# A change to a kernel

A Trainium2 kernel in Tile for eight cores. Each change is traced through the code before it is run; then its result is given, and at the end why.

## The reference

~~~python
import numpy as np
import jax
import jax.numpy as jnp
def _softmax(x, axis=-1):
    return jax.nn.softmax(x, axis=axis)
def _gelu(x):
    return jax.nn.gelu(x, approximate=True)
def _silu(x):
    return jax.nn.silu(x)
def _sigmoid(x):
    return jax.nn.sigmoid(x)
def _layernorm(x, axis=-1, eps=1e-05):
    m = jnp.mean(x, axis=axis, keepdims=True)
    v = jnp.var(x, axis=axis, keepdims=True)
    return (x - m) / jnp.sqrt(v + eps)
def _scatter_add(tgt, idx, src, axis=0):
    return tgt.at[idx].add(src)
def _segment_sum(src, seg, n):
    return jax.ops.segment_sum(src, seg, n)
kernel_name = 'mk_seq_preln_d1_jaxref_r8_57d99f'
def setup_float32(seed: int=0):
    np.random.seed(seed)
    _w = jnp.asarray
    def _L0_attn_setup():
        import jax, jax.numpy as jnp
        import numpy as np
        D = 128
        HEAD_DIM = 64
        NHEADS = D // HEAD_DIM
        def _attention(x, wq_w, wq_b, wk_w, wk_b, wv_w, wv_b, wo_w, wo_b):
            B, S, _ = x.shape
            q = x @ wq_w.T + wq_b
            k = x @ wk_w.T + wk_b
            v = x @ wv_w.T + wv_b
            q = q.reshape(B, S, NHEADS, HEAD_DIM).transpose(0, 2, 1, 3)
            k = k.reshape(B, S, NHEADS, HEAD_DIM).transpose(0, 2, 1, 3)
            v = v.reshape(B, S, NHEADS, HEAD_DIM).transpose(0, 2, 1, 3)
            scale = jnp.sqrt(jnp.asarray(HEAD_DIM, dtype=x.dtype))
            logits = jnp.einsum('bhik,bhjk->bhij', q, k) / scale
            A = jax.nn.softmax(logits, axis=-1)
            preout = jnp.einsum('bhij,bhjd->bhid', A, v)
            preout = preout.transpose(0, 2, 1, 3).reshape(B, S, D)
            return preout @ wo_w.T + wo_b
        key = jax.random.key(0)
        ks = jax.random.split(key, 9)
        B, S = (4, 256)
        scale = 1.0 / np.sqrt(D)
        inp = {'x': jax.random.normal(ks[0], (B, S, D), dtype=jnp.float32)}
        names = ['wq', 'wk', 'wv', 'wo']
        for i, n in enumerate(names):
            inp[n + '_w'] = jax.random.normal(ks[1 + 2 * i], (D, D), dtype=jnp.float32) * scale
            inp[n + '_b'] = jax.random.normal(ks[2 + 2 * i], (D,), dtype=jnp.float32) * scale
        return inp
    _L0_attn_in = _L0_attn_setup()
    def _L0_ffn_setup():
        import jax, jax.numpy as jnp
        import numpy as np
        BLOCK = 16
        _GRID = jnp.array([0.0, 0.5, 1.0, 1.5, 2.0, 3.0, 4.0, 6.0], dtype=jnp.float32)
        _MID = jnp.array([0.25, 0.75, 1.25, 1.75, 2.5, 3.5, 5.0], dtype=jnp.float32)
        def fp4_quant_dequant(x):
            shape = x.shape
            xb = x.reshape(shape[:-1] + (shape[-1] // BLOCK, BLOCK))
            scale = jnp.max(jnp.abs(xb), axis=-1, keepdims=True) / 6.0
            scale = jnp.maximum(scale, jnp.float32(1e-12))
            xn = xb / scale
            idx = jnp.searchsorted(_MID, jnp.abs(xn))
            q = _GRID[idx] * jnp.sign(xn) * scale
            return q.reshape(shape)
        def fp4_linear(x, w):
            xq = fp4_quant_dequant(x)
            wq = fp4_quant_dequant(w)
            return jnp.einsum('bsk,nk->bsn', xq, wq)
        key = jax.random.key(0)
        k1, k2, k3, k4 = jax.random.split(key, 4)
        H, I = (128, 352)
        x = jax.random.normal(k1, (4, 512, H), dtype=jnp.float32)
        w_gate = jax.random.normal(k2, (I, H), dtype=jnp.float32) * 0.02
        w_up = jax.random.normal(k3, (I, H), dtype=jnp.float32) * 0.02
        w_down = jax.random.normal(k4, (H, I), dtype=jnp.float32) * 0.02
        return {'x': x, 'w_gate': w_gate, 'w_up': w_up, 'w_down': w_down}
    _L0_ffn_in = _L0_ffn_setup()
    _d = {'L0_attn_x': _L0_attn_in['x'], 'L0_attn_wq_w': _L0_attn_in['wq_w'], 'L0_attn_wq_b': _L0_attn_in['wq_b'], 'L0_attn_wk_w': _L0_attn_in['wk_w'], 'L0_attn_wk_b': _L0_attn_in['wk_b'], 'L0_attn_wv_w': _L0_attn_in['wv_w'], 'L0_attn_wv_b': _L0_attn_in['wv_b'], 'L0_attn_wo_w': _L0_attn_in['wo_w'], 'L0_attn_wo_b': _L0_attn_in['wo_b'], 'L0_ffn_w_gate': _L0_ffn_in['w_gate'], 'L0_ffn_w_up': _L0_ffn_in['w_up'], 'L0_ffn_w_down': _L0_ffn_in['w_down']}
    _x0 = _d['L0_attn_x']
    _d['L0_attn_x'] = jax.random.normal(jax.random.fold_in(jax.random.key(0), 1), (16, 512, 128), dtype=_x0.dtype)
    del _x0
    return _d
def reference_float32(L0_attn_x, L0_attn_wq_w, L0_attn_wq_b, L0_attn_wk_w, L0_attn_wk_b, L0_attn_wv_w, L0_attn_wv_b, L0_attn_wo_w, L0_attn_wo_b, L0_ffn_w_gate, L0_ffn_w_up, L0_ffn_w_down):
    def _L0_attn_ref(x, wq_w, wq_b, wk_w, wk_b, wv_w, wv_b, wo_w, wo_b):
        import jax, jax.numpy as jnp
        import numpy as np
        D = 128
        HEAD_DIM = 64
        NHEADS = D // HEAD_DIM
        def _attention(x, wq_w, wq_b, wk_w, wk_b, wv_w, wv_b, wo_w, wo_b):
            B, S, _ = x.shape
            q = x @ wq_w.T + wq_b
            k = x @ wk_w.T + wk_b
            v = x @ wv_w.T + wv_b
            q = q.reshape(B, S, NHEADS, HEAD_DIM).transpose(0, 2, 1, 3)
            k = k.reshape(B, S, NHEADS, HEAD_DIM).transpose(0, 2, 1, 3)
            v = v.reshape(B, S, NHEADS, HEAD_DIM).transpose(0, 2, 1, 3)
            scale = jnp.sqrt(jnp.asarray(HEAD_DIM, dtype=x.dtype))
            logits = jnp.einsum('bhik,bhjk->bhij', q, k) / scale
            A = jax.nn.softmax(logits, axis=-1)
            preout = jnp.einsum('bhij,bhjd->bhid', A, v)
            preout = preout.transpose(0, 2, 1, 3).reshape(B, S, D)
            return preout @ wo_w.T + wo_b
        return _attention(x, wq_w, wq_b, wk_w, wk_b, wv_w, wv_b, wo_w, wo_b)
    def _L0_ffn_ref(x, w_gate, w_up, w_down):
        import jax, jax.numpy as jnp
        import numpy as np
        BLOCK = 16
        _GRID = jnp.array([0.0, 0.5, 1.0, 1.5, 2.0, 3.0, 4.0, 6.0], dtype=jnp.float32)
        _MID = jnp.array([0.25, 0.75, 1.25, 1.75, 2.5, 3.5, 5.0], dtype=jnp.float32)
        def fp4_quant_dequant(x):
            shape = x.shape
            xb = x.reshape(shape[:-1] + (shape[-1] // BLOCK, BLOCK))
            scale = jnp.max(jnp.abs(xb), axis=-1, keepdims=True) / 6.0
            scale = jnp.maximum(scale, jnp.float32(1e-12))
            xn = xb / scale
            idx = jnp.searchsorted(_MID, jnp.abs(xn))
            q = _GRID[idx] * jnp.sign(xn) * scale
            return q.reshape(shape)
        def fp4_linear(x, w):
            xq = fp4_quant_dequant(x)
            wq = fp4_quant_dequant(w)
            return jnp.einsum('bsk,nk->bsn', xq, wq)
        gate = fp4_linear(x, w_gate)
        y = fp4_linear(x, w_up)
        h = jax.nn.silu(gate) * y
        return fp4_linear(h, w_down)
    x = L0_attn_x
    x = x + _L0_attn_ref(_layernorm(x, axis=-1), L0_attn_wq_w, L0_attn_wq_b, L0_attn_wk_w, L0_attn_wk_b, L0_attn_wv_w, L0_attn_wv_b, L0_attn_wo_w, L0_attn_wo_b)
    x = x + _L0_ffn_ref(_layernorm(x, axis=-1), L0_ffn_w_gate, L0_ffn_w_up, L0_ffn_w_down)
    return x
_drawn_inputs = setup_float32
def setup_float32(seed=0):
    import zlib
    import numpy as np
    out = dict(_drawn_inputs(seed))
    spreads = {}
    factors = {'L0_attn_wq_b': 5.414,
     'L0_attn_wk_b': 8.0,
     'L0_ffn_w_gate': 5.815,
     'L0_ffn_w_up': 5.686,
     'L0_ffn_w_down': 5.723}
    for name, (base, spread) in spreads.items():
        noise = np.random.default_rng([zlib.crc32(name.encode()), seed]).standard_normal(out[name].shape)
        drawn = base * np.exp(spread * noise) if base else spread * noise
        out[name] = jnp.asarray(drawn.astype(out[name].dtype))
    for name, factor in factors.items():
        out[name] = (out[name] * factor).astype(out[name].dtype)
    return out
def setup_inputs():
    return {k: jnp.asarray(v).astype(jnp.bfloat16) for k, v in setup_float32(0).items()}
def reference(**inputs):
    out = reference_float32(**{k: v.astype(jnp.float32) for k, v in inputs.items()})
    return jax.tree.map(lambda v: v.astype(jnp.bfloat16), out)
~~~

## The kernel

This version passes the check below.

~~~python
import concourse.tile as tile
import concourse.bass as bass
from concourse import mybir
F32, F16, BF16 = mybir.dt.float32, mybir.dt.float16, mybir.dt.bfloat16
A = mybir.AluOpType
AF = mybir.ActivationFunctionType
AX = mybir.AxisListType
CORES = ("core_a", "core_b", "hbm")
ONE_DOWN = 1.0 - 2.0**-12
def input_shard_spec():
    return {
        "L0_attn_x": (CORES, None, None),
        "L0_ffn_w_gate": (CORES, None),
        "L0_ffn_w_up": (CORES, None),
        "L0_ffn_w_down": (("core_a", "core_b"), "hbm"),
    }
def kernel(tc, ins, outs):
    nc = tc.nc
    x_in = ins["L0_attn_x"]
    out = outs[0]
    V, S, G, T = nc.vector, nc.scalar, nc.gpsimd, nc.tensor
    from contextlib import ExitStack
    ctx = ExitStack()
    with ctx:
        cst = ctx.enter_context(tc.sbuf_pool(name="cst", bufs=1))
        wk = ctx.enter_context(tc.sbuf_pool(name="wk", bufs=3))
        ps = ctx.enter_context(tc.psum_pool(name="ps", bufs=2))
        def pt(tag, shape, dt, name):
            return ps.tile(shape, dt, name=name, tag=tag)
        x_sb = cst.tile([128, 2, 4, 128], BF16, name="x_sb")
        w_sb = {n: cst.tile([128, 128], BF16, name=n + "_sb") for n in ("wq", "wk", "wv", "wo")}
        bq = cst.tile([128, 1], BF16, name="bq")
        bk = cst.tile([128, 1], BF16, name="bk")
        bo = cst.tile([128, 1], BF16, name="bo")
        bv = cst.tile([128, 1], BF16, name="bv")
        wf = cst.tile([128, 176], BF16, name="wf")
        G.memset(wf[:], 0.0)
        def load_x(b, eng):
            eng.dma_start(out=x_sb[:, b], in_=x_in[b].rearrange("(p t) f -> p t f", t=4))
        def load_b(t, n, eng):
            with nc.allow_non_contiguous_dma(reason="small bias"):
                eng.dma_start(out=t[:], in_=ins[f"L0_attn_{n}_b"][:].rearrange("(d o) -> d o", o=1))
        load_x(0, nc.sync)
        load_x(1, nc.scalar)
        for n, e in (("wq", nc.sync), ("wk", nc.scalar), ("wv", nc.sync), ("wo", nc.scalar)):
            e.dma_start(out=w_sb[n][:], in_=ins[f"L0_attn_{n}_w"][:, :])
        load_b(bq, "wq", nc.sync)
        load_b(bk, "wk", nc.scalar)
        nc.sync.dma_start(out=wf[0:44, 0:128], in_=ins["L0_ffn_w_gate"][:, :])
        nc.scalar.dma_start(out=wf[44:88, 0:128], in_=ins["L0_ffn_w_up"][:, :])
        nc.sync.dma_start(out=wf[96:128, :], in_=ins["L0_ffn_w_down"][:, :])
        load_b(bv, "wv", nc.sync)
        load_b(bo, "wo", nc.sync)
        idb = cst.tile([128, 128], BF16, name="idb")
        idh = cst.tile([128, 128], F16, name="idh")
        cen = cst.tile([128, 128], BF16, name="cen")
        mhalf = cst.tile([128, 8], F32, name="mhalf")
        qT = cst.tile([128, 2, 2, 512], F16, name="qT")
        kT = cst.tile([128, 2, 2, 512], F16, name="kT")
        va = cst.tile([128, 2, 4, 2, 65], F16, name="va")
        mcz = cst.tile([128, 4, 4, 128], F16, name="mcz")
        hq = cst.tile([128, 8, 384], BF16, name="hq")
        wfq = cst.tile([128, 192], F16, name="wfq")
        V.memset(mhalf[:], -0.5)
        V.memset(qT[64:128].rearrange("p a b f -> p (a b f)").bitcast(F32), 0.0)
        G.memset(idb[:], 0.0)
        G.affine_select(out=idb[:], in_=idb[:], compare_op=A.not_equal, fill=1.0, base=0, pattern=[[-1, 128]], channel_multiplier=1)
        V.tensor_copy(out=idh[:], in_=idb[:])
        G.memset(kT[64:128].rearrange("p a b f -> p (a b f)").bitcast(F32), 0.0)
        G.memset(kT[64:65].rearrange("p a b f -> p (a b f)"), 1.0)
        G.memset(va[:, :, :, :, 64:65], 1.0)
        V.memset(mcz[:].rearrange("p a b f -> p (a b f)").bitcast(F32), 0.0)
        G.memset(cen[:], -1.0 / 128)
        G.affine_select(out=cen[:], in_=cen[:], compare_op=A.not_equal, fill=127.0 / 128, base=0, pattern=[[-1, 128]], channel_multiplier=1)
        G.memset(wfq[:, 176:192], 0.0)
        G.memset(hq[:].rearrange("p i (c j) -> p i c j", c=2)[:, :, :, 176:192], 0.0)
        bqs = cst.tile([128, 1], F32, name="bqs")
        bkf = cst.tile([128, 1], F32, name="bkf")
        bvf = cst.tile([128, 1], F32, name="bvf")
        bob = cst.tile([128, 128], BF16, name="bob")
        xn = cst.tile([128, 2, 4, 128], F16, name="xn")
        st = cst.tile([128, 8, 6], F32, name="st")
        mv = cst.tile([128, 8, 2], F32, name="mv")
        rs1 = cst.tile([128, 8], F32, name="rs1")
        def ln_stats(b):
            for t in range(4):
                i = b * 4 + t
                V.bn_stats(out=st[:, i, :], in_=x_sb[:, b, t, :])
                V.bn_aggr(out=mv[:, i, :], in_=st[:, i, :])
            sl = slice(b * 4, b * 4 + 4)
            V.tensor_scalar(out=rs1[:, sl], in0=mv[:, sl, 1], scalar1=1e-5, scalar2=None, op0=A.add)
            G.tensor_tensor(out=rs1[:, sl], in0=rs1[:, sl], in1=mhalf[:, sl], op=A.pow)
        def ln_norm(b):
            for t in range(4):
                i = b * 4 + t
                V.tensor_scalar(out=xn[:, b, t, :], in0=x_sb[:, b, t, :], scalar1=mv[:, i, 0:1], scalar2=rs1[:, i:i + 1],
                                op0=A.subtract, op1=A.mult)
        wT = {}
        def w_trans(n):
            p = pt("m", [128, 128], BF16, "p_wt")
            T.transpose(p[:], w_sb[n][:], idb[:])
            wT[n] = cst.tile([128, 128], BF16, name=n + "T")
            S.copy(out=wT[n][:], in_=p[:])
        xT = cst.tile([128, 2, 512], BF16, name="xT")
        xnT = cst.tile([128, 2, 512], F16, name="xnT")
        def x_trans(b):
            p = pt("m", [128, 4, 128], BF16, "p_xT")
            for t in range(4):
                T.transpose(p[:, t, :], x_sb[:, b, t, :], idb[:])
            S.copy(out=xT[:, b, :], in_=p[:].rearrange("p t f -> p (t f)"))
        def xn_trans(b):
            p = pt("m", [128, 4, 128], F16, "p_xnT")
            for t in range(4):
                T.transpose(p[:, t, :], xn[:, b, t, :], idh[:])
            V.tensor_copy(out=xnT[:, b, :], in_=p[:].rearrange("p t f -> p (t f)"))
        def qk(b):
            pq = pt("X", [128, 512], F32, "p_q")
            T.matmul(pq[:], lhsT=wT["wq"][:], rhs=xnT[:, b, :], start=True, stop=True)
            pk = pt("X", [128, 512], F32, "p_k")
            T.matmul(pk[:], lhsT=wT["wk"][:], rhs=xnT[:, b, :], start=True, stop=True)
            for h in range(2):
                hs = slice(h * 64, h * 64 + 64)
                S.activation(out=qT[0:64, b, h, :], in_=pq[hs, :], func=AF.Identity, scale=0.125, bias=bqs[hs, :])
                if b == 0:
                    V.tensor_scalar(out=kT[0:64, b, h, :], in0=pk[hs, :], scalar1=bkf[hs, :], scalar2=None, op0=A.add)
                else:
                    S.activation(out=kT[0:64, b, h, :], in_=pk[hs, :], func=AF.Identity, bias=bkf[hs, :])
        def vproj(b):
            pv = pt("o", [128, 4, 2, 64], F32, "p_v")
            for t in range(4):
                T.matmul(pv[:, t].rearrange("p h d -> p (h d)"), lhsT=xnT[:, b, t * 128:(t + 1) * 128], rhs=wT["wv"][:], start=True, stop=True)
            S.copy(out=va[:, b, :, :, 0:64], in_=pv[:])
        on = cst.tile([128, 2, 4, 128], F16, name="on")
        exs = {}
        state = {}
        def att_max(u):
            b, h = divmod(u, 2)
            for t in range(4):
                pl = pt("L", [128, 512], F32, "pl")
                T.matmul(pl[:], lhsT=qT[:, b, h, t * 128:(t + 1) * 128], rhs=kT[:, b, h, :], start=True, stop=True)
                V.tensor_reduce(out=mcz[:, u, t, 64:65], in_=pl[:], axis=AX.X, op=A.max, negate=True)
        def att_row(u):
            b, h = divmod(u, 2)
            pr = pt("m", [128, 512], F16, "p_mr")
            for t in range(4):
                T.transpose(pr[:, t * 128:(t + 1) * 128], mcz[:, u, t, :], idh[:])
            V.tensor_copy(out=qT[64:65, b, h, :], in_=pr[64:65, :])
        def att_exp(u):
            b, h = divmod(u, 2)
            ex = wk.tile([128, 4, 512], F16, name="ex")
            exs[u] = ex
            for t in range(4):
                pe = pt("X", [128, 512], F32, "pe")
                T.matmul(pe[:], lhsT=kT[:, b, h, t * 128:(t + 1) * 128], rhs=qT[:, b, h, :], start=True, stop=True)
                state["exp"] = S.activation(out=ex[:, t, :], in_=pe[:], func=AF.Exp)
        def att_out(u):
            b, h = divmod(u, 2)
            ex = exs[u]
            po = pt("o", [128, 4, 65], F32, "p_o")
            for t in range(4):
                for j in range(4):
                    T.matmul(po[:, t, :], lhsT=ex[:, j, t * 128:(t + 1) * 128], rhs=va[:, b, j, h, :], start=(j == 0), stop=(j == 3))
            ri = wk.tile([128, 4, 1], F32, name="ri")
            V.reciprocal(out=ri[:], in_=po[:, :, 64:65])
            V.tensor_tensor(out=on[:, b, :, h * 64:h * 64 + 64], in0=po[:, :, 0:64], in1=ri[:].broadcast_to([128, 4, 64]), op=A.mult)
        wr = cst.tile([128, 8, 184], F16, name="wr")
        wsend = cst.tile([128, 184], F16, name="wsend")
        wdC = cst.tile([128, 4, 32], F16, name="wdC")
        def quant_w():
            v = wf[:].rearrange("p (b k) -> p b k", k=16)
            am = wk.tile([128, 11, 1], F32, name="amw")
            V.tensor_reduce(out=am[:, :, 0], in_=v, axis=AX.X, op=A.max, apply_absolute_value=True)
            s = wk.tile([128, 11, 1], F32, name="sw")
            V.tensor_scalar(out=s[:], in0=am[:], scalar1=1.0 / 6, scalar2=1e-12, op0=A.mult, op1=A.max)
            iv = wk.tile([128, 11, 1], F32, name="ivw")
            V.reciprocal(out=iv[:], in_=s[:])
            xv = wk.tile([128, 176], F32, name="xvw")
            V.scalar_tensor_tensor(out=xv[:].rearrange("p (b k) -> p b k", k=16), in0=v, scalar=ONE_DOWN,
                                   in1=iv[:].broadcast_to([128, 11, 16]), op0=A.mult, op1=A.mult)
            fp4_round(xv[:], 176, s[:].broadcast_to([128, 11, 16]), wfq[:, 0:176].rearrange("p (b k) -> p b k", k=16), "w")
            p = pt("m", [128, 3, 128], F16, "p_w")
            T.transpose(p[:, 0, :], wfq[:, 0:128], idh[:])
            T.transpose(p[0:64, 1, :], wfq[:, 128:192], idh[:])
            T.transpose(p[64:128, 1, :], wfq[:, 0:64], idh[:])
            T.transpose(p[:, 2, :], wfq[:, 64:192], idh[:])
            V.tensor_copy(out=wsend[:, 0:88], in_=p[:, 0, 0:88])
            V.tensor_copy(out=wsend[:, 88:184].rearrange("p (a n) -> p a n", a=3), in_=p[:, :, 96:128])
        def send_w():
            with tc.collective(replica_groups=[list(range(8))], shared_outs=[wr[:]], sems=1) as cc:
                (recv,) = cc.sems
                inc = cc.remote_dma_broadcast_einops(wr[:], wsend[:], remote_sem=recv, repeat="R p f -> S p R f")
                cc.wait_inc(recv, 16, acquire=[wr[:]])
            G.tensor_copy(out=wdC[0:64], in_=wr[0:64, 0::2, 120:152])
            G.tensor_copy(out=wdC[64:128], in_=wr[64:128, 1::2, 120:152])
        def fp4_round(xnv, n, s_b, dst, tag):
            E = wk.tile([128, n], BF16, name="E" + tag)
            S.activation(out=E[:], in_=xnv, func=AF.Abs, scale=512.0)
            V.tensor_scalar(out=E[:], in0=E[:], scalar1=640.0, scalar2=None, op0=A.max)
            t = wk.tile([128, n], F16, name="t" + tag)
            V.tensor_tensor(out=t[:], in0=xnv, in1=E[:], op=A.add)
            q = wk.tile([128, n], BF16, name="q" + tag)
            V.tensor_tensor(out=q[:], in0=t[:], in1=E[:], op=A.subtract)
            G.tensor_tensor(out=dst, in0=q[:].rearrange("p (b k) -> p b k", k=16), in1=s_b, op=A.mult)
        onT = cst.tile([128, 2, 512], F16, name="onT")
        xqT = cst.tile([128, 2, 512], F16, name="xqT")
        woh = cst.tile([128, 128], F16, name="woh")
        wol = cst.tile([128, 128], F16, name="wol")
        y = cst.tile([128, 2, 4, 128], BF16, name="y")
        NOSYNC = mybir.DependencyInfo(mybir.DependencyClass.NoSync, mybir.DependencyReason.DATA)
        rs2s = {}
        def wo_center():
            p = pt("m", [128, 128], F32, "p_woc")
            T.matmul(p[:], lhsT=w_sb["wo"][:], rhs=cen[:], start=True, stop=True)
            S.copy(out=woh[:], in_=p[:])
            V.tensor_tensor(out=wol[:], in0=p[:], in1=woh[:], op=A.subtract)
        def ln2(b):
            p = pt("m", [128, 4, 128], F16, "p_onT")
            for t in range(4):
                T.transpose(p[:, t, :], on[:, b, t, :], idh[:])
            S.activation(out=onT[:, b, :], in_=p[:].rearrange("p t f -> p (t f)"), func=AF.Identity, bias=bvf[:])
            px = pt("o", [128, 4, 128], F32, "p_x1")
            for t in range(4):
                ts_ = slice(t * 128, (t + 1) * 128)
                T.matmul(px[:, t, :], lhsT=xT[:, b, ts_], rhs=cen[:], start=True, stop=False)
                T.matmul(px[:, t, :], lhsT=bob[:], rhs=cen[:], start=False, stop=False)
                T.matmul(px[:, t, :], lhsT=onT[:, b, ts_], rhs=wol[:], start=False, stop=False)
                T.matmul(px[:, t, :], lhsT=onT[:, b, ts_], rhs=woh[:], start=False, stop=True)
            ss = wk.tile([128, 4], F32, name="ss")
            junk = wk.tile([128, 128], F16, name="junk")
            for t in range(4):
                S.activation(out=junk[:], in_=px[:, t, :], func=AF.Square, accum_out=ss[:, t:t + 1])
            va2 = wk.tile([128, 4], F32, name="va2")
            G.tensor_scalar(out=va2[:], in0=ss[:], scalar1=1.0 / 128, scalar2=1e-5, op0=A.mult, op1=A.add)
            rs2 = wk.tile([128, 4], F32, name="rs2")
            rs2s[b] = rs2
            G.tensor_tensor(out=rs2[:], in0=va2[:], in1=mhalf[:, 0:4], op=A.pow)
            am = wk.tile([128, 4, 8], F32, name="amx")
            V.tensor_reduce(out=am[:], in_=px[:].rearrange("p t (b k) -> p t b k", k=16), axis=AX.X, op=A.max, apply_absolute_value=True)
            sd = wk.tile([128, 4, 1], F32, name="sd")
            V.scalar_tensor_tensor(out=sd[:, :, 0], in0=va2[:], scalar=1e-12, in1=rs2[:], op0=A.mult, op1=A.mult)
            s = wk.tile([128, 4, 8], F32, name="sx")
            V.scalar_tensor_tensor(out=s[:], in0=am[:], scalar=1.0 / 6, in1=sd[:].broadcast_to([128, 4, 8]), op0=A.mult, op1=A.max)
            iv = wk.tile([128, 32, 1], F32, name="ivx")
            s32 = s[:].rearrange("p t (b o) -> p (t b) o", o=1)
            V.reciprocal(out=iv[:], in_=s32)
            xv = wk.tile([128, 512], F32, name="xvx")
            V.tensor_tensor(out=xv[:].rearrange("p (b k) -> p b k", k=16), in0=px[:].rearrange("p t (b k) -> p (t b) k", k=16),
                            in1=iv[:].broadcast_to([128, 32, 16]), op=A.mult)
            xq = wk.tile([128, 4, 128], F16, name="xq")
            fp4_round(xv[:], 512, s32.broadcast_to([128, 32, 16]), xq[:].rearrange("p t (b k) -> p (t b) k", k=16), "x")
            p = pt("m", [128, 4, 128], F16, "p_xqT")
            for t in range(4):
                T.transpose(p[:, t, :], xq[:, t, :], idh[:])
            V.tensor_copy(out=xqT[:, b, :], in_=p[:].rearrange("p t f -> p (t f)"))
        def ffn_up(b, ts):
            n = len(ts)
            hh = wk.tile([128, 704], F32, name="hh")
            for u, t in enumerate(ts):
                lt = xqT[:, b, t * 128:(t + 1) * 128]
                pg = pt("L", [128, 352], F32, "pg")
                T.matmul(pg[:], lhsT=lt, rhs=wr[:, :, 0:44], start=True, stop=True)
                pu = pt("X", [128, 352], F32, "pu")
                T.matmul(pu[:], lhsT=lt, rhs=wr[:, :, 44:88], start=True, stop=True)
                sg = wk.tile([128, 352], F32, name="sg")
                si = S.activation(out=sg[:], in_=pg[:], func=AF.Silu, scale=rs2s[b][:, t:t + 1])
                tc.add_manual_dep(si.ins, state["exp"].ins.name, NOSYNC, reason="exp before silu")
                V.scalar_tensor_tensor(out=hh[:, u * 352:(u + 1) * 352], in0=pu[:], scalar=rs2s[b][:, t:t + 1], in1=sg[:], op0=A.mult, op1=A.mult)
            N = 352 * n
            hv = hh[:, 0:N].rearrange("p (b k) -> p b k", k=16)
            am = wk.tile([128, 44, 1], F32, name="amh")
            V.tensor_reduce(out=am[:, 0:22 * n, 0], in_=hv, axis=AX.X, op=A.max, apply_absolute_value=True)
            s = wk.tile([128, 44, 1], F32, name="sh")
            V.tensor_scalar(out=s[:, 0:22 * n], in0=am[:, 0:22 * n], scalar1=1.0 / 6, scalar2=1e-12, op0=A.mult, op1=A.max)
            iv = wk.tile([128, 44, 1], F32, name="ivh")
            V.reciprocal(out=iv[:, 0:22 * n], in_=s[:, 0:22 * n])
            xv = wk.tile([128, 704], F32, name="xvh")
            V.tensor_tensor(out=xv[:, 0:N].rearrange("p (b k) -> p b k", k=16), in0=hv, in1=iv[:, 0:22 * n].broadcast_to([128, 22 * n, 16]), op=A.mult)
            E = wk.tile([128, 704], BF16, name="Eh")
            S.activation(out=E[:, 0:N], in_=xv[:, 0:N], func=AF.Abs, scale=512.0)
            V.tensor_scalar(out=E[:, 0:N], in0=E[:, 0:N], scalar1=640.0, scalar2=None, op0=A.max)
            tt = wk.tile([128, 704], F16, name="th")
            V.tensor_tensor(out=tt[:, 0:N], in0=xv[:, 0:N], in1=E[:, 0:N], op=A.add)
            q = wk.tile([128, 704], BF16, name="qh")
            V.tensor_tensor(out=q[:, 0:N], in0=tt[:, 0:N], in1=E[:, 0:N], op=A.subtract)
            for u, t in enumerate(ts):
                G.tensor_tensor(out=hq[:, b * 4 + t].rearrange("p (c j) -> p c j", c=2)[:, :, 0:176].rearrange("p c (b k) -> p c b k", k=16),
                                in0=q[:, u * 352:(u + 1) * 352].rearrange("p (c b k) -> p c b k", c=2, k=16),
                                in1=s[:, u * 22:(u + 1) * 22, :].rearrange("p (c b) o -> p c b o", c=2).broadcast_to([128, 2, 11, 16]), op=A.mult)
        def ffn_down(b, ts):
            for t in ts:
                hrow = hq[:, b * 4 + t]
                ph = pt("m", [128, 3, 128], BF16, "p_hT")
                for c in range(3):
                    T.transpose(ph[:, c, :], hrow[:, c * 128:(c + 1) * 128], idb[:])
                hT = wk.tile([128, 3, 128], BF16, name="hT")
                S.copy(out=hT[:], in_=ph[:])
                py = pt("o", [128, 128], F32, "p_y")
                T.matmul(py[:], lhsT=idb[:], rhs=x_sb[:, b, t, :], start=True, stop=False)
                T.matmul(py[:], lhsT=bob[:], rhs=idb[:], start=False, stop=False)
                T.matmul(py[:], lhsT=onT[:, b, t * 128:(t + 1) * 128], rhs=wT["wo"][:], start=False, stop=False)
                T.matmul(py[:], lhsT=hT[:, 0, :], rhs=wr[:, 0::2, 88:120], start=False, stop=False)
                T.matmul(py[:], lhsT=hT[:, 1, :], rhs=wdC[:].rearrange("p a n -> p (a n)"), start=False, stop=False)
                T.matmul(py[:], lhsT=hT[:, 2, :], rhs=wr[:, 1::2, 152:184], start=False, stop=True)
                S.copy(out=y[:, b, t, :], in_=py[:])
        ln_stats(0)
        ln_stats(1)
        w_trans("wq")
        w_trans("wk")
        w_trans("wv")
        V.tensor_scalar(out=bqs[:], in0=bq[:], scalar1=0.125, scalar2=None, op0=A.mult)
        V.tensor_copy(out=bkf[:], in_=bk[:])
        ln_norm(0)
        xn_trans(0)
        qk(0)
        vproj(0)
        ln_norm(1)
        xn_trans(1)
        att_max(0)
        att_row(0)
        quant_w()
        send_w()
        att_max(1)
        qk(1)
        att_exp(0)
        vproj(1)
        att_row(1)
        att_max(2)
        x_trans(0)
        w_trans("wo")
        V.tensor_copy(out=bvf[:], in_=bv[:])
        V.tensor_copy(out=bob[:], in_=bo[:].broadcast_to([128, 128]))
        wo_center()
        att_exp(1)
        att_out(0)
        att_row(2)
        att_max(3)
        x_trans(1)
        att_exp(2)
        att_out(1)
        att_row(3)
        ln2(0)
        att_out(2)
        att_exp(3)
        att_out(3)
        pieces = [(0, (0, 1)), (0, (2, 3)), (1, (0, 1)), (1, (2, 3))]
        ya = [cst.tile([128, 8, 128 * len(ts)], BF16, name=f"ya{i}") for i, (b, ts) in enumerate(pieces)]
        with tc.collective(replica_groups=[list(range(8))], shared_outs=[t[:] for t in ya], sems=len(pieces)) as cc:
            recvs = cc.sems
            def gather(i):
                b, ts = pieces[i]
                cc.remote_dma_broadcast_einops(ya[i][:], y[:, b, ts[0]:ts[-1] + 1, :].rearrange("p t f -> p (t f)"), remote_sem=recvs[i], repeat="R p f -> S p R f")
            ffn_up(0, (0, 1))
            ln2(1)
            ffn_up(0, (2, 3))
            ffn_down(0, (0, 1))
            gather(0)
            ffn_up(1, (0, 1))
            ffn_down(0, (2, 3))
            gather(1)
            ffn_up(1, (2, 3))
            ffn_down(1, (0, 1))
            gather(2)
            ffn_down(1, (2, 3))
            gather(3)
            for i, (b, ts) in enumerate(pieces):
                cc.wait_inc(recvs[i], 16, acquire=[ya[i][:]])
        ov = out[:, :, :].rearrange("(r b) (p t) f -> b p r t f", b=2, t=4)
        for i, (b, ts) in enumerate(pieces):
            nc.sync.dma_start(out=ov[b][:, :, ts[0]:ts[-1] + 1, :].rearrange("p r t f -> p r (t f)"), in_=ya[i][:])
~~~

## The check

Each version is built for the chip and then run in the instruction-level simulator with its race detector on. The run must end, and the outputs must be finite and agree with the reference within bounds. A version can fail by a data race, a semaphore race, a deadlock, NaN or inf, wrong values, a read of memory that it has not written, or a refusal by the build. The simulator fills memory that was never written with NaN and refuses most reads of bytes that still belong to an earlier tile. Tile gives a tile its slot at its first write; tiles of one tag take their slots in the order in which the code first writes them, while other ready work may be reordered; a deadlock over slots is found when the kernel is built.

## Change 1, to the kernel above

~~~diff
--- before.py
+++ after.py
@@ -7,6 +7,7 @@
 AX = mybir.AxisListType
 CORES = ("core_a", "core_b", "hbm")
 ONE_DOWN = 1.0 - 2.0**-12
+ONES16 = 0.007826805114746094
 def input_shard_spec():
     return {
         "L0_attn_x": (CORES, None, None),
@@ -25,8 +26,9 @@
         cst = ctx.enter_context(tc.sbuf_pool(name="cst", bufs=1))
         wk = ctx.enter_context(tc.sbuf_pool(name="wk", bufs=3))
         ps = ctx.enter_context(tc.psum_pool(name="ps", bufs=2))
+        ps1 = ctx.enter_context(tc.psum_pool(name="ps1", bufs=1))
         def pt(tag, shape, dt, name):
-            return ps.tile(shape, dt, name=name, tag=tag)
+            return (ps1 if tag in ("m", "t") else ps).tile(shape, dt, name=name, tag=tag)
         x_sb = cst.tile([128, 2, 4, 128], BF16, name="x_sb")
         w_sb = {n: cst.tile([128, 128], BF16, name=n + "_sb") for n in ("wq", "wk", "wv", "wo")}
         bq = cst.tile([128, 1], BF16, name="bq")
@@ -34,7 +36,7 @@
         bo = cst.tile([128, 1], BF16, name="bo")
         bv = cst.tile([128, 1], BF16, name="bv")
         wf = cst.tile([128, 176], BF16, name="wf")
-        G.memset(wf[:], 0.0)
+        V.memset(wf[:], 0.0)
         def load_x(b, eng):
             eng.dma_start(out=x_sb[:, b], in_=x_in[b].rearrange("(p t) f -> p t f", t=4))
         def load_b(t, n, eng):
@@ -64,16 +66,17 @@
         V.memset(mhalf[:], -0.5)
         V.memset(qT[64:128].rearrange("p a b f -> p (a b f)").bitcast(F32), 0.0)
         G.memset(idb[:], 0.0)
+        G.memset(kT[64:128].rearrange("p a b f -> p (a b f)").bitcast(F32), 0.0)
         G.affine_select(out=idb[:], in_=idb[:], compare_op=A.not_equal, fill=1.0, base=0, pattern=[[-1, 128]], channel_multiplier=1)
-        V.tensor_copy(out=idh[:], in_=idb[:])
-        G.memset(kT[64:128].rearrange("p a b f -> p (a b f)").bitcast(F32), 0.0)
-        G.memset(kT[64:65].rearrange("p a b f -> p (a b f)"), 1.0)
-        G.memset(va[:, :, :, :, 64:65], 1.0)
         V.memset(mcz[:].rearrange("p a b f -> p (a b f)").bitcast(F32), 0.0)
-        G.memset(cen[:], -1.0 / 128)
-        G.affine_select(out=cen[:], in_=cen[:], compare_op=A.not_equal, fill=127.0 / 128, base=0, pattern=[[-1, 128]], channel_multiplier=1)
-        G.memset(wfq[:, 176:192], 0.0)
-        G.memset(hq[:].rearrange("p i (c j) -> p i c j", c=2)[:, :, :, 176:192], 0.0)
+        G.memset(kT[64:65].rearrange("p a b f -> p (a b f)").bitcast(F32), ONES16)
+        S.copy(out=idh[:], in_=idb[:])
+        def late_consts():
+            G.memset(va[:, :, :, :, 64:65], 1.0)
+            G.memset(wfq[:, 176:192], 0.0)
+            G.memset(cen[:], -1.0 / 128)
+            G.affine_select(out=cen[:], in_=cen[:], compare_op=A.not_equal, fill=127.0 / 128, base=0, pattern=[[-1, 128]], channel_multiplier=1)
+            G.memset(hq[:].rearrange("p i (c j) -> p i c j", c=2)[:, :, :, 176:192], 0.0)
         bqs = cst.tile([128, 1], F32, name="bqs")
         bkf = cst.tile([128, 1], F32, name="bkf")
         bvf = cst.tile([128, 1], F32, name="bvf")
@@ -97,14 +100,14 @@
                                 op0=A.subtract, op1=A.mult)
         wT = {}
         def w_trans(n):
-            p = pt("m", [128, 128], BF16, "p_wt")
+            p = pt("t", [128, 128], BF16, "p_wt")
             T.transpose(p[:], w_sb[n][:], idb[:])
             wT[n] = cst.tile([128, 128], BF16, name=n + "T")
             S.copy(out=wT[n][:], in_=p[:])
         xT = cst.tile([128, 2, 512], BF16, name="xT")
         xnT = cst.tile([128, 2, 512], F16, name="xnT")
         def x_trans(b):
-            p = pt("m", [128, 4, 128], BF16, "p_xT")
+            p = pt("t", [128, 4, 128], BF16, "p_xT")
             for t in range(4):
                 T.transpose(p[:, t, :], x_sb[:, b, t, :], idb[:])
             S.copy(out=xT[:, b, :], in_=p[:].rearrange("p t f -> p (t f)"))
@@ -178,7 +181,7 @@
             V.scalar_tensor_tensor(out=xv[:].rearrange("p (b k) -> p b k", k=16), in0=v, scalar=ONE_DOWN,
                                    in1=iv[:].broadcast_to([128, 11, 16]), op0=A.mult, op1=A.mult)
             fp4_round(xv[:], 176, s[:].broadcast_to([128, 11, 16]), wfq[:, 0:176].rearrange("p (b k) -> p b k", k=16), "w")
-            p = pt("m", [128, 3, 128], F16, "p_w")
+            p = pt("t", [128, 3, 128], F16, "p_w")
             T.transpose(p[:, 0, :], wfq[:, 0:128], idh[:])
             T.transpose(p[0:64, 1, :], wfq[:, 128:192], idh[:])
             T.transpose(p[64:128, 1, :], wfq[:, 0:64], idh[:])
@@ -209,12 +212,12 @@
         NOSYNC = mybir.DependencyInfo(mybir.DependencyClass.NoSync, mybir.DependencyReason.DATA)
         rs2s = {}
         def wo_center():
-            p = pt("m", [128, 128], F32, "p_woc")
+            p = pt("t", [128, 128], F32, "p_woc")
             T.matmul(p[:], lhsT=w_sb["wo"][:], rhs=cen[:], start=True, stop=True)
             S.copy(out=woh[:], in_=p[:])
             V.tensor_tensor(out=wol[:], in0=p[:], in1=woh[:], op=A.subtract)
         def ln2(b):
-            p = pt("m", [128, 4, 128], F16, "p_onT")
+            p = pt("t", [128, 4, 128], F16, "p_onT")
             for t in range(4):
                 T.transpose(p[:, t, :], on[:, b, t, :], idh[:])
             S.activation(out=onT[:, b, :], in_=p[:].rearrange("p t f -> p (t f)"), func=AF.Identity, bias=bvf[:])
@@ -225,17 +228,19 @@
                 T.matmul(px[:, t, :], lhsT=bob[:], rhs=cen[:], start=False, stop=False)
                 T.matmul(px[:, t, :], lhsT=onT[:, b, ts_], rhs=wol[:], start=False, stop=False)
                 T.matmul(px[:, t, :], lhsT=onT[:, b, ts_], rhs=woh[:], start=False, stop=True)
+            xc = wk.tile([128, 4, 128], F32, name="xc")
+            S.copy(out=xc[:], in_=px[:])
             ss = wk.tile([128, 4], F32, name="ss")
             junk = wk.tile([128, 128], F16, name="junk")
             for t in range(4):
-                S.activation(out=junk[:], in_=px[:, t, :], func=AF.Square, accum_out=ss[:, t:t + 1])
+                S.activation(out=junk[:], in_=xc[:, t, :], func=AF.Square, accum_out=ss[:, t:t + 1])
             va2 = wk.tile([128, 4], F32, name="va2")
             G.tensor_scalar(out=va2[:], in0=ss[:], scalar1=1.0 / 128, scalar2=1e-5, op0=A.mult, op1=A.add)
             rs2 = wk.tile([128, 4], F32, name="rs2")
             rs2s[b] = rs2
             G.tensor_tensor(out=rs2[:], in0=va2[:], in1=mhalf[:, 0:4], op=A.pow)
             am = wk.tile([128, 4, 8], F32, name="amx")
-            V.tensor_reduce(out=am[:], in_=px[:].rearrange("p t (b k) -> p t b k", k=16), axis=AX.X, op=A.max, apply_absolute_value=True)
+            V.tensor_reduce(out=am[:], in_=xc[:].rearrange("p t (b k) -> p t b k", k=16), axis=AX.X, op=A.max, apply_absolute_value=True)
             sd = wk.tile([128, 4, 1], F32, name="sd")
             V.scalar_tensor_tensor(out=sd[:, :, 0], in0=va2[:], scalar=1e-12, in1=rs2[:], op0=A.mult, op1=A.mult)
             s = wk.tile([128, 4, 8], F32, name="sx")
@@ -244,15 +249,15 @@
             s32 = s[:].rearrange("p t (b o) -> p (t b) o", o=1)
             V.reciprocal(out=iv[:], in_=s32)
             xv = wk.tile([128, 512], F32, name="xvx")
-            V.tensor_tensor(out=xv[:].rearrange("p (b k) -> p b k", k=16), in0=px[:].rearrange("p t (b k) -> p (t b) k", k=16),
+            V.tensor_tensor(out=xv[:].rearrange("p (b k) -> p b k", k=16), in0=xc[:].rearrange("p t (b k) -> p (t b) k", k=16),
                             in1=iv[:].broadcast_to([128, 32, 16]), op=A.mult)
             xq = wk.tile([128, 4, 128], F16, name="xq")
             fp4_round(xv[:], 512, s32.broadcast_to([128, 32, 16]), xq[:].rearrange("p t (b k) -> p (t b) k", k=16), "x")
-            p = pt("m", [128, 4, 128], F16, "p_xqT")
+            p = pt("t", [128, 4, 128], F16, "p_xqT")
             for t in range(4):
                 T.transpose(p[:, t, :], xq[:, t, :], idh[:])
             V.tensor_copy(out=xqT[:, b, :], in_=p[:].rearrange("p t f -> p (t f)"))
-        def ffn_up(b, ts):
+        def ffn_up(b, ts, xeng=G, qeng=G):
             n = len(ts)
             hh = wk.tile([128, 704], F32, name="hh")
             for u, t in enumerate(ts):
@@ -274,7 +279,7 @@
             iv = wk.tile([128, 44, 1], F32, name="ivh")
             V.reciprocal(out=iv[:, 0:22 * n], in_=s[:, 0:22 * n])
             xv = wk.tile([128, 704], F32, name="xvh")
-            V.tensor_tensor(out=xv[:, 0:N].rearrange("p (b k) -> p b k", k=16), in0=hv, in1=iv[:, 0:22 * n].broadcast_to([128, 22 * n, 16]), op=A.mult)
+            xeng.tensor_tensor(out=xv[:, 0:N].rearrange("p (b k) -> p b k", k=16), in0=hv, in1=iv[:, 0:22 * n].broadcast_to([128, 22 * n, 16]), op=A.mult)
             E = wk.tile([128, 704], BF16, name="Eh")
             S.activation(out=E[:, 0:N], in_=xv[:, 0:N], func=AF.Abs, scale=512.0)
             V.tensor_scalar(out=E[:, 0:N], in0=E[:, 0:N], scalar1=640.0, scalar2=None, op0=A.max)
@@ -283,13 +288,13 @@
             q = wk.tile([128, 704], BF16, name="qh")
             V.tensor_tensor(out=q[:, 0:N], in0=tt[:, 0:N], in1=E[:, 0:N], op=A.subtract)
             for u, t in enumerate(ts):
-                G.tensor_tensor(out=hq[:, b * 4 + t].rearrange("p (c j) -> p c j", c=2)[:, :, 0:176].rearrange("p c (b k) -> p c b k", k=16),
+                qeng.tensor_tensor(out=hq[:, b * 4 + t].rearrange("p (c j) -> p c j", c=2)[:, :, 0:176].rearrange("p c (b k) -> p c b k", k=16),
                                 in0=q[:, u * 352:(u + 1) * 352].rearrange("p (c b k) -> p c b k", c=2, k=16),
                                 in1=s[:, u * 22:(u + 1) * 22, :].rearrange("p (c b) o -> p c b o", c=2).broadcast_to([128, 2, 11, 16]), op=A.mult)
         def ffn_down(b, ts):
             for t in ts:
                 hrow = hq[:, b * 4 + t]
-                ph = pt("m", [128, 3, 128], BF16, "p_hT")
+                ph = pt("mt"[t % 2], [128, 3, 128], BF16, "p_hT")
                 for c in range(3):
                     T.transpose(ph[:, c, :], hrow[:, c * 128:(c + 1) * 128], idb[:])
                 hT = wk.tile([128, 3, 128], BF16, name="hT")
@@ -303,42 +308,43 @@
                 T.matmul(py[:], lhsT=hT[:, 2, :], rhs=wr[:, 1::2, 152:184], start=False, stop=True)
                 S.copy(out=y[:, b, t, :], in_=py[:])
         ln_stats(0)
-        ln_stats(1)
         w_trans("wq")
         w_trans("wk")
-        w_trans("wv")
         V.tensor_scalar(out=bqs[:], in0=bq[:], scalar1=0.125, scalar2=None, op0=A.mult)
         V.tensor_copy(out=bkf[:], in_=bk[:])
         ln_norm(0)
         xn_trans(0)
+        ln_stats(1)
         qk(0)
+        w_trans("wv")
+        late_consts()
         vproj(0)
         ln_norm(1)
-        xn_trans(1)
         att_max(0)
+        quant_w()
         att_row(0)
-        quant_w()
         send_w()
         att_max(1)
+        xn_trans(1)
+        att_exp(0)
+        x_trans(0)
+        att_row(1)
         qk(1)
-        att_exp(0)
         vproj(1)
-        att_row(1)
-        att_max(2)
-        x_trans(0)
         w_trans("wo")
         V.tensor_copy(out=bvf[:], in_=bv[:])
         V.tensor_copy(out=bob[:], in_=bo[:].broadcast_to([128, 128]))
         wo_center()
+        x_trans(1)
+        att_out(0)
         att_exp(1)
-        att_out(0)
+        att_out(1)
+        ln2(0)
+        att_max(2)
         att_row(2)
         att_max(3)
-        x_trans(1)
         att_exp(2)
-        att_out(1)
         att_row(3)
-        ln2(0)
         att_out(2)
         att_exp(3)
         att_out(3)
@@ -357,10 +363,12 @@
             ffn_up(1, (0, 1))
             ffn_down(0, (2, 3))
             gather(1)
-            ffn_up(1, (2, 3))
+            ffn_up(1, (2,), V, V)
             ffn_down(1, (0, 1))
             gather(2)
-            ffn_down(1, (2, 3))
+            ffn_up(1, (3,), V, V)
+            ffn_down(1, (2,))
+            ffn_down(1, (3,))
             gather(3)
             for i, (b, ts) in enumerate(pieces):
                 cc.wait_inc(recvs[i], 16, acquire=[ya[i][:]])
~~~

### Trace

1. The diff, in order.
- `ONES16` is a new constant.
- Pool `ps1` (one buffer) takes tags "m" and "t"; `ps` keeps "X", "o" and "L".
- `wf` is cleared on V instead of G.
- The kT clear moves up, the ones row is written through an F32 view, and `idh` is copied on S.
- The memsets of `va`, `wfq`, `cen` and `hq` move into `late_consts()`.
- `w_trans`, `x_trans`, `p_w`, `p_woc`, `p_onT` and `p_xqT` move to tag "t".
- `ln2` copies `px` to a new F32 tile `xc`, and three readers use `xc`.
- `ffn_up` takes `xeng` and `qeng`; `ffn_down` picks "m" or "t" by `t % 2`.
- The call order changes, and the last piece is split into two `ffn_up` calls and two `ffn_down` calls.

2. PSUM space. Before: four tags times two slots, 8 banks. After: X, o and L with two each make 6, plus m and t with one each make 8. The Trainium skill's PSUM page gives 8 banks of 2 KiB per partition. The widest tiles on m and t are 512 F16 or BF16 (1024 bytes), so each fits one bank. The sum is exactly full, not over.

3. Can one slot on "t" or "m" deadlock? The order on "t" is wq, wk, wv, p_w, x_trans(0), wo, p_woc, x_trans(1), onT(0), xqT(0), onT(1), xqT(1), then `p_hT` for odd t. On "m" it is xnT(0), p_mr(0), xnT(1), p_mr(1), p_mr(2), p_mr(3), then `p_hT` for even t. A cycle needs a holder whose release depends on a later tile of the same tag.
- In `wo_center` the last readers are `S.copy` and the `wol` subtraction, both within the function.
- In `ln2`, `p_onT` is freed by the onT activation, and `p_xqT` is written later from xq, which depends on px, which depends on onT.
- In `quant_w`, p_w is released by two V copies, neither of which waits for the collective.
- In `ffn_down`, ph is released by the hT copy.
No tile is held across a call, so each release precedes the next write in the printed order.

4. Two-slot tags. `qk` holds p_q and p_k together on X, both read there; "pe" and "pu" are consumed singly. On "o", `p_x1` is now released by `S.copy(out=xc[:], in_=px[:])` alone. Tag ex has three slots: exp(3) reuses exp(0)'s slot, and `att_out(0)` comes well before. These close.

5. Is `ONES16` really two F16 ones? F16 1.0 is 0x3C00, so the word is 0x3C003C00. The exponent field is 0x78 = 120, giving 2^-7, and the mantissa is 0x3C00 = 15360. The value is 0.0078125 × (1 + 15360/8388608) = 0.0078125 + 0.00001430511474609375 = 0.00782680511474609375. The constant equals that to float precision, and the word is exact in F32. The view of row 64 is 2048 F16, 1024 F32 words. It follows the 64:128 clear on the same tile, which Tile orders as a write after a write.

6. `idh` on S: BF16 zeros and ones copied to F16 are exact, and idb's `affine_select` is traced before the copy. `wf` on V: the three DMAs overwrite rows 0:44, 44:88 and 96:128, and Tile orders them after the memset; rows 88:96 stay zero.

7. Is every late constant traced before its first reader? `late_consts()` sits after `w_trans("wv")`. The first reader of column 64 of `va` is `att_out(0)`; of `wfq[:,176:192]`, the transposes in `quant_w`; of `cen`, `wo_center`; of the `hq` padding, `ffn_down`. All come later in the code. `vproj(0)` writes only columns 0:64 of va.

8. Reordered calls, traced by data.
- `ln_stats(1)` precedes `ln_norm(1)`; `xn_trans(1)` follows that and precedes `qk(1)`.
- wT["wq"] and wT["wk"] precede `qk(0)`; wT["wv"] precedes `vproj(0)`.
- `att_max(u)` needs row 64 of qT to be zero. For u=0 and u=1 the order is max(0), row(0), max(1), row(1), and each row write touches only its own (b,h). For u=2 and u=3, `qk(1)` is earlier, and max(2), row(2), max(3), exp(2), row(3) keeps max before row.
- `att_exp(0)` follows row(0), `att_exp(1)` follows row(1), exp(2) follows row(2), exp(3) follows row(3).
Could exp(1) run on an unshifted row? `att_row(1)` is written before `att_exp(1)`, and Tile tracks that read.

9. `ln2(0)` now comes before att_max(2). It reads on[:,0] for both heads (out(0) and out(1) done), xT[:,0], bob, bvf, woh, wol and cen: all traced earlier. `ln2(1)` runs after `att_out(3)` and after `x_trans(1)`.

10. `xc`: F32 from F32 PSUM, so no value changes. It adds 2048 bytes × 3 = 6 KiB per partition, and the rest of the pools lies far under 208 KiB. The four accumulation groups in px are opened and closed one after another, so each `start=True` clears bits of closed groups only.

11. Engine legality in `ffn_up`. With G, the product reads hh and iv and writes xv: all SBUF, so the Trainium skill's rule against GpSimd touching PSUM is not engaged. With V, the hq write has three free dims, [2, 11, 16], with BF16 and F32 inputs in SBUF starting at partition 0, so the quadrant hazard does not arise.

12. Split pieces. `ffn_up(1, (2,), V, V)`: n=1, N=352, s[:, 0:22], u=0, target hq[:,6]. `ffn_up(1, (3,), V, V)` targets hq[:,7]. `ffn_down(1,(2,))` uses "m" and y[:,1,2]; `(3,)` uses "t" and y[:,1,3]. `gather(3)` sends y[:,1,2:4] after both, and `gather(2)` sends slots 0:2. All eight hq rows are produced before use, and `state["exp"]` is already exp(3).

13. Semaphores: still one for weights and four for pieces, each met by one broadcast and one wait of 16. `quant_w` moves ahead of `att_row(0)` but stays before `send_w`.

14. Weighing. No fault was found. The riskiest access is the single-slot "t" bank shared by p_w, ln2 and odd `p_hT`; every holder is released by lines in its own function. The F32 ones pattern is closed by the bit arithmetic. The forecast is a pass, with residual doubt over slot scheduling around the collectives.

Verdict before the run: it passes the check (chance of passing: 88 in 100).

### Result

The version passed the check.

## Why change 1 passed

A near version gave wrong values:

~~~text
AssertionError: relative error 9.167412e-01 > 2e-2
assert 0.9167411912727631 < 0.02
~~~

From that version to this one:

~~~diff
--- before.py
+++ after.py
@@ -37,4 +37,5 @@
         bv = cst.tile([128, 1], BF16, name="bv")
         wf = cst.tile([128, 176], BF16, name="wf")
+        V.memset(wf[:], 0.0)
         def load_x(b, eng):
             eng.dma_start(out=x_sb[:, b], in_=x_in[b].rearrange("(p t) f -> p t f", t=4))
@@ -69,5 +70,4 @@
         G.affine_select(out=idb[:], in_=idb[:], compare_op=A.not_equal, fill=1.0, base=0, pattern=[[-1, 128]], channel_multiplier=1)
         V.memset(mcz[:].rearrange("p a b f -> p (a b f)").bitcast(F32), 0.0)
-        V.memset(wf[:], 0.0)
         G.memset(kT[64:65].rearrange("p a b f -> p (a b f)").bitcast(F32), ONES16)
         S.copy(out=idh[:], in_=idb[:])
~~~

The easiest break is in `wf`, whose clear moves from G to V. Its rows are loaded by three DMAs: `wf[0:44, 0:128]`, `wf[44:88, 0:128]` and `wf[96:128, :]`. Here `V.memset(wf[:], 0.0)` is written before them. Tile tracks writes over one tile in code order, so each load waits for the clear and lands on zeros. Rows 88:96 and columns 128:176 of rows 0:88, which no DMA fills, keep those zeros.

The near version has the same memset after the `mcz` clear, below the DMAs. Tile then orders the clear after the loads, so every loaded weight is wiped before `quant_w` reads `wf`. The scale falls to the floor `1e-12`, `wfq` becomes zero, and all cores broadcast zero weights. Everything stays finite, but the FFN term is lost and the output is likely only x plus attention. That fits `relative error 9.167412e-01 > 2e-2`. The message names no buffer, but these memset lines are the only lines that differ.

The deciding rule is in the code, read with Tile's program-order dependency tracking: a later write to the same bytes wins, without any race to report. The other new risks also close: eight PSUM banks exactly filled, single "m" and "t" slots released inside their own functions, and a bit-exact `ONES16`. A chip run is not run.

The trace in hindsight. The forecast was right. Step 6 decided the case: it placed the `wf` memset before the three DMAs and named Tile's ordering, which is exactly what the near version lost. It listed only rows 88:96 as staying zero; columns 128:176 of rows 0:88 do too. Recounted: six plus two banks make 8, 0x3C003C00 has exponent 120 and mantissa 15360, `xc` adds 6 KiB. The pass settles the residual doubt of step 14 over slot scheduling around the collectives: the build found no cycle.

To carry over. When a clear of a partly loaded tile changes engine or place, check that it still stands before every load into the bytes it clears in the code, because Tile keeps the written order of writes to the same bytes and a late clear silently erases the data.
